# A change to a kernel

A Trainium2 kernel in raw Bass. Each change is traced through the code before it is run; then its result is given, and at the end why.

## The inputs

From the reference program:

~~~python
kernel_name = 'mk_flamingo_gated_d2_seqx_r4_4aa9a5'
~~~

The reference program's inputs, by name, type and shape:

~~~text
x: float32 [16, 256, 256]
ctx_768: float32 [16, 256, 192]
mask_BxS2_bk0: bool [16, 256]
g_xattn: float32 [2]
g_ffn: float32 [2]
L0_xattn_ln_x_g: float32 [192]
L0_xattn_ln_x_b: float32 [192]
L0_xattn_ln_l_g: float32 [256]
L0_xattn_ln_l_b: float32 [256]
L0_xattn_qn_g: float32 [64]
L0_xattn_kn_g: float32 [64]
L0_xattn_Wq: float32 [256, 256]
L0_xattn_Wkv: float32 [512, 192]
L0_xattn_Wlkv: float32 [512, 256]
L0_xattn_Wo: float32 [256, 256]
L0_xattn_bo: float32 [256]
L0_ffn_Wg: float32 [8, 256]
L0_ffn_W1: float32 [8, 352, 256]
L0_ffn_W2: float32 [8, 352, 256]
L0_ffn_W3: float32 [8, 256, 352]
L0_ffn_Ws1: float32 [352, 256]
L0_ffn_Ws2: float32 [352, 256]
L0_ffn_Ws3: float32 [256, 352]
L1_xattn_Wq: float32 [256, 256]
L1_xattn_bq: float32 [256]
L1_xattn_Wk: float32 [192, 256]
L1_xattn_bk: float32 [256]
L1_xattn_Wv: float32 [192, 256]
L1_xattn_bv: float32 [256]
L1_ffn_w_red: float32 [256, 16]
L1_ffn_wg: float32 [8, 16]
L1_ffn_W1: float32 [8, 256, 512]
L1_ffn_b1: float32 [8, 512]
L1_ffn_W2: float32 [8, 512, 256]
L1_ffn_b2: float32 [8, 256]
~~~

## The kernel

This version passes the check below. Parts that the changes do not touch are left out, as marked.

~~~python
import numpy as np
import concourse.bass as bass
from concourse import mybir
from contextlib import ExitStack
F32 = mybir.dt.float32
F16 = mybir.dt.float16
I32 = mybir.dt.int32
U32 = mybir.dt.uint32
U8 = mybir.dt.uint8
ALU = mybir.AluOpType
ACT = mybir.ActivationFunctionType
AX = mybir.AxisListType
ds = bass.ds
P = 128
B, S, C = 16, 256, 256
DC = 192
H, D = 4, 64
T = S // P
KC = C // P
NT = B * T
NTOK = B * S
E = 8
# ... lines 23 to 36 left out
class Chain:
    def __init__(self, eng, sem, base=0):
        self.eng, self.sem, self.base, self.n = eng, sem, base, 0
    def link(self, ins):
        self.n += 1
        ins.then_inc(self.sem, 1)
        self.eng.wait_ge(self.sem, self.base + self.n)
    def mark(self, ins):
        self.n += 1
        ins.then_inc(self.sem, 1)
    def wait(self):
        self.eng.wait_ge(self.sem, self.base + self.n)
# ... lines 49 to 56 left out
def program(nc, a, out):
    root = ExitStack()
    with root:
# ... lines 60 to 74 left out
        g["headsel"] = sb("head_select", [P, 2])
# ... lines 76 to 129 left out
def phase_constants(nc, a, g):
    with ExitStack() as c:
        sem = lambda n: phase_semaphore(nc, g, n)
        filled, chosen, gates_in, gates_done = sem("c_filled"), sem("c_chosen"), sem("c_gates_in"), sem("c_gates_done")
        graw = c.enter_context(nc.sbuf_tensor("gates_raw", [P, 4], F32))
        with nc.Block() as block:
# ... lines 136 to 144 left out
            def _(v):
# ... lines 146 to 149 left out
                v.memset(g["headsel"][:], 0.0).then_inc(filled, 1)
                v.wait_ge(filled, 1)
                v.memset(g["headsel"][0:D, 0:1], 1.0)
                v.memset(g["headsel"][D:P, 1:2], 1.0)
# ... lines 154 to 167 left out
def split_weights(nc, g, name, pieces):
    with ExitStack() as c:
        sem = lambda n: phase_semaphore(nc, g, n)
# ... lines 171 to 222 left out
def count(value):
    return max(value, 0) if isinstance(value, int) else value
def within(i, n):
    return not isinstance(i, int) or 0 <= i < n
def over_batches(eng, first, step, last=B - 3, peeled=4):
    for n in range(first, peeled):
        step(n, n % 2)
    end = peeled + (last + 1 - peeled) // 2 * 2
# ... lines 231 to 237 stand in the diff
        self.nc, self.g, self.K, self.SL, self.PR, self.RUN, self.rows, self.wg = nc, g, K, SL, PR, RUN, rows, wg
        sb = lambda n, s, d=F32: c.enter_context(nc.sbuf_tensor(f"{tag}_{n}", s, d))
        sem = lambda n: phase_semaphore(nc, g, f"{tag}_{n}")
        self.mv = sb("mean_var", [P, T, 2])
        self.st = sb("stats", [P, T, 6])
        self.rstd = sb("rstd", [P, T])
# ... lines 244 to 248 left out
        self.oh = [sb(f"onehot{k}", [P, T, E]) for k in range(K)]
# ... lines 250 to 254 left out
        self.slf = sb("slot_f", [P, T, K])
        self.idx = [sb(f"slot_idx{p}", [P, K, T], I32) for p in range(2)]
# ... lines 257 to 265 left out
        self.exp_ready = sem("exp_ready")
        self.assigned_ready = sem("assigned_ready")
        self.prefix_ready = sem("prefix_ready")
        self.idx_ready = sem("idx_ready")
        self.scattered = [sem(f"scattered{p}") for p in range(2)]
        self.stored = [sem(f"stored{p}") for p in range(2)]
# ... lines 272 to 278 stand in the diff
        ch.link(pool.tensor_tensor(self.rstd[:], self.mv[:, :, 1], self.g["epst"][:, 0:T], ALU.add))
        ch.mark(pool.tensor_tensor(self.rstd[:], self.rstd[:], self.g["mhalf"][:, 0:T], ALU.pow))
        ch.wait()
        pool.sem_inc(self.rstd_ready, 1)
    def vector_stats(self, v, n, x, ch):
        v.sem_inc(self.g["carried_v"], 1)
# ... lines 285 to 287 left out
        v.sem_inc(self.g["carried_v"], 1)
# ... lines 289 to 291 left out
    def vector_z(self, v, n, p, x, shared):
        v.wait_ge(self.rstd_ready, n + 1)
        v.wait_ge(self.scattered[p], count((n - p) * (8 * self.K * T)))
# ... lines 295 to 315 left out
    def pe_prefix(self, pe, n, bank):
        pe.wait_ge(self.assigned_ready, n + 1)
        g = self.g
        pe.matmul(bank[:, 0, :], g["triu"][:], self.A[:, 0, :], start=True, stop=True)
        pe.matmul(bank[:, 1, :], g["triu"][:], self.A[:, 1, :], start=True, stop=False)
        pe.matmul(bank[:, 1, :], g["ones"][:], self.A[:, 0, :], start=False, stop=True)
        pe.matmul(bank[:, 2, :], g["ones"][:], self.A[:, 0, :], start=True, stop=False)
        pe.matmul(bank[:, 2, :], g["ones"][:], self.A[:, 1, :], start=False, stop=True).then_inc(self.prefix_ready, 1)
# ... lines 324 to 326 left out
    def vector_choose(self, v, n, p, logits, ch):
# ... lines 328 to 331 left out
        for k in range(self.K):
# ... lines 333 to 337 left out
            if k == 0 and self.K == 2:
                ch.link(v.scalar_tensor_tensor(self.work[:], self.oh[0][:], -BIG, self.L[:], ALU.mult, ALU.add))
                src = self.work
        if self.K == 2:
            ch.link(v.tensor_tensor(self.A[:], self.oh[0][:], self.oh[1][:], ALU.add))
        else:
            ch.link(v.tensor_copy(self.A[:], self.oh[0][:]))
        v.sem_inc(self.assigned_ready, 1)
        ch.mark(v.tensor_tensor(self.d[:, :, 0:E], self.L[:], bc(self.m[0][:]), ALU.subtract))
# ... lines 347 to 353 stand in the diff
        ch.mark(v.tensor_copy(self.PR[:, ds(n * T, T), 0], self.sum[:]))
        if self.K == 2:
            ch.mark(v.tensor_tensor(self.PR[:, ds(n * T, T), 1], self.sum[:], self.ex[:, :, E], ALU.mult))
        v.wait_ge(self.prefix_ready, n + 1)
        ch.link(v.tensor_tensor(self.pos[:], prefix[:, 0:T, :], self.RUN[:].unsqueeze(1).to_broadcast([P, T, E]), ALU.add))
        ch.mark(v.tensor_tensor(self.RUN[:], self.RUN[:], prefix[:, T, :], ALU.add))
        for k in range(self.K):
            ch.link(v.tensor_tensor(self.eq[:], self.oh[k][:], self.pos[:], ALU.mult))
            ch.link(v.tensor_reduce(self.slf[:, :, k], self.eq[:], AX.X, ALU.add))
        ch.mark(v.tensor_copy(self.SL[:, ds(n * T, T), :], self.slf[:]))
        ch.link(v.tensor_copy(self.idx[p][:].rearrange("p k t -> p t k"), self.slf[:]))
        v.sem_inc(self.idx_ready, 1)
        assert ch.n == self.steps, ch.n
    def pool_scatter(self, pool, n, p):
        pool.wait_ge(self.idx_ready, n + 1)
        pool.sem_inc(self.g["carried"], 1)
        for k in range(self.K):
            for t in range(T):
                pool.indirect_dma_start(self.rows, bass.IndirectOffsetOnAxis(ap=self.idx[p][:, k, t:t + 1], axis=0),
                                        self.z[p][:, t, :], None).then_inc(self.scattered[p], 16)
    def finish(self, eng, shared):
        for p in range(2):
            eng.wait_ge(self.scattered[p], (B // 2) * self.K * T * 16)
            if shared:
                eng.wait_ge(self.stored[p], (B // 2) * 16)
def phase_attn0(nc, a, g):
    NS1 = DC - P
    with ExitStack() as c:
        sb = lambda n, s, d=F32: c.enter_context(nc.sbuf_tensor(f"a0_{n}", s, d))
        pb = lambda n: c.enter_context(nc.psum_tensor(f"a0_{n}", [P, 512], F32))
        sem = lambda n: phase_semaphore(nc, g, f"a0_{n}")
        wq, wo = sb("wq", [P, KC, C]), sb("wo", [P, KC, C])
        wl, wc = sb("wlkv", [P, KC, 2 * C]), sb("wkv", [P, 2, 2 * C])
# ... lines 387 to 390 left out
        gains, gmax, gneg = sb("gain_rows", [P, 2, D]), sb("gain_bound", [P, 1]), sb("gain_products", [P, D])
# ... lines 392 to 396 left out
        lT, cT = sb("lat_cols", [P, KC, S]), sb("ctx_cols", [P, 2, S])
        qs, sq = sb("q_tokens", [P, T * H, D]), sb("q_squares", [P, T * H, D])
        qn = sb("q_norm", [P, T, C])
        ksq = sb("k_squares", [P, 2, 512])
# ... lines 401 to 405 left out
        va = [sb(f"v_ones{p}", [P, 4, H, D + 1]) for p in range(2)]
        pm = [sb(f"probs{i}", [P, 4, S]) for i in range(2)]
        rs = sb("o_rsum", [P, T, H])
        on = sb("o_norm", [P, T, C])
        onT = sb("o_cols", [P, KC, S])
        xo = sb("x_mid", [P, T, C])
        RB = [pb("front0"), pb("front1")]
        TA, TB = pb("tail_cols"), pb("tail_rows")
        SC = [pb("scores0"), pb("scores1")]
        O = [pb("out0"), pb("out1")]
        rt = Route(nc, g, c, "r0", 2, g["SL0"], g["PR0"], g["RUN0"], g["z0"], wg)
# ... lines 417 to 419 left out
        proj_ready, freed_act, freed_dve = sem("proj_ready"), sem("proj_freed_act"), sem("proj_freed_dve")
        s1_ksq, s1_ssq, s1_ssk, s1_ss, s1_rq, s1_rr = (sem(f"s1_{x}") for x in ("ksq", "ssq", "ssk", "ss", "rq", "rr"))
        KSUM = TB[:, 256:256 + 16]
        s1_qn, s1_qturned, s1_qT = (sem(f"s1_{x}") for x in ("qn", "qturned", "qT"))
        scores, exps, pv = sem("scores"), sem("exps"), sem("pv")
        s2_on, s2_turned, s2_cols, s2_wo = (sem(f"s2_{x}") for x in ("on", "turned", "cols", "wo"))
# ... lines 426 to 428 left out
        loads = [(wq[:], a["wq0"].rearrange("(k p) f -> p k f", p=P)), (wo[:], a["wo0"].rearrange("(k p) f -> p k f", p=P)),
                 (wl[:], a["wlkv0"].rearrange("(k p) f -> p k f", p=P)),
# ... lines 431 to 433 left out
                 (gains[:, 0, :], a["qn"].rearrange("(o n) -> o n", o=1).to_broadcast([P, D])),
                 (gains[:, 1, :], a["kn"].rearrange("(o n) -> o n", o=1).to_broadcast([P, D])),
                 (masku[:], a["mask"])]
        small = [(lng[:, k:k + 1], a["ln_l_g"][k * P:(k + 1) * P]) for k in range(KC)] + \
# ... lines 438 to 440 left out
                [(gqk[h * D:(h + 1) * D, :], a["qn"]) for h in range(2)] + [(knraw[h * D:(h + 1) * D, :], a["kn"]) for h in range(2)]
        small = [(dst, src.rearrange("(p o) -> p o", o=1)) for dst, src in small]
        n_consts = 16 * (len(loads) + len(small))
        with nc.Block() as block:
            @block.sync
            def _(sp):
# ... lines 447 to 453 left out
                def store(m, p):
                    sp.wait_ge(rt.z_ready, m + 1)
                    sp.dma_start(g["z0"][ds(m * S + SHARED, S), :].rearrange("(t p) c -> p t c", p=P), rt.z[p][:]).then_inc(rt.stored[p], 16)
                def step(n, q):
                    if within(n + 3, B):
                        load(n + 3, 1 - q)
                    if within(n - 1, B):
                        store(n - 1, 1 - q)
                over_batches(sp, -3, step, B - 4)
                rt.finish(sp, True)
            @block.gpsimd
            def _(pool):
                def rstd(m):
                    ch = Chain(pool, p1, m * P1)
# ... lines 468 to 475 left out
                    pool.sem_inc(s1_rstd, 1)
                    assert ch.n == P1, ch.n
                def squares(m, p):
                    pool.wait_ge(s1_ssk, count(m))
                    for i in range(2):
                        pool.wait_ge(freed_act, 3 * m + 2 + i)
                        ins = pool.tensor_tensor(ksq[:, i, :], kT[p][:, i, :], kT[p][:, i, :], ALU.mult)
                    ins.then_inc(s1_ksq, 1)
# ... lines 484 to 491 left out
                def step(n, q):
                    if within(n + 2, B):
                        rstd(n + 2)
                    if within(n - 1, B):
                        rt.pool_rstd(pool, n - 1)
                    if within(n + 1, B):
# ... lines 498 to 511 stand in the diff
                    ins.then_inc(s1_cols, 1)
                    act.wait_ge(s1_turned, 2 * m + 2)
                    for k, (o, w) in enumerate(CTX_CHUNKS):
                        ins = act.activation(cT[0:w, k, :], RB[1][0:w, k * S:(k + 1) * S], ACT.Identity, bias=cnb[0:w, k:k + 1], scale=cng[0:w, k:k + 1])
# ... lines 516 to 526 stand in the diff
                    act.activation(qT[p][:].rearrange("p k s -> p (k s)"), RB[1][:], ACT.Copy, scale=gqk[:, 0:1]).then_inc(s1_qT, 1)
                def head(m, p, h):
                    for jp in range(2):
                        if jp == 0:
                            act.wait_ge(pv, count(4 * m + h - 1) if h else count(4 * m))
                        act.wait_ge(scores, 8 * m + 2 * h + jp + 1)
                        if h == 0 and jp == 0:
                            act.wait_ge(s1_rr, m + 1)
                        for j in range(2):
                            jt = jp + 2 * (1 - j)
                            b = maskf[:, ds(m, 1), jt] if jt < 2 else bias[:, 0:1]
                            act.activation(pm[h % 2][:, jt, :], SC[jp][:, j * S:(j + 1) * S], ACT.Exp, bias=b,
                                           scale=rr[p][:, jt * 4 + h:jt * 4 + h + 1]).then_inc(exps, 1)
# ... lines 540 to 543 left out
                def step(n, q):
                    core, front, tail = within(n, B), within(n + 1, B), within(n - 1, B)
                    if core:
                        head(n, q, 0)
                    if tail:
                        tail_cols(n - 1)
                    if front:
                        front_cols(n + 1)
                    if core:
                        head(n, q, 1)
                    if front:
                        front_qk(n + 1, 1 - q)
                    if core:
                        head(n, q, 2)
                    if tail:
                        rt.act_cols(act, n - 1, TA[:].rearrange("p (k s) -> p k s", k=KC))
                    if core:
                        head(n, q, 3)
                    if front:
                        front_q(n + 1, 1 - q)
                    if tail:
                        rt.act_exp(act, n - 1)
                over_batches(act, -1, step)
            @block.vector
            def _(v):
                v.wait_ge(consts_in, n_consts)
                ch = Chain(v, const_step)
                ch.link(v.scalar_tensor_tensor(gqk[:], gqk[:], D ** -0.5, knraw[:], ALU.mult, ALU.mult))
                ch.link(v.tensor_tensor(gneg[:], gains[:, 0, :], gains[:, 1, :], ALU.mult))
                ch.link(v.tensor_reduce(gmax[:], gneg[:], AX.X, ALU.max, apply_absolute_value=True))
                ch.link(v.tensor_scalar(bias[:], gmax[:], -(D ** 0.5), None, ALU.mult))
# ... lines 575 to 578 left out
                for p in range(2):
                    ch.mark(v.memset(va[p][:], 1.0))
                ch.wait()
                v.sem_inc(consts_ready, 3)
                chains = {}
                def pre_stats(m, p):
                    ch = chains["front"] = Chain(v, d0, m * D0)
# ... lines 586 to 591 left out
                    v.sem_inc(g["carried_v"], 1)
# ... lines 593 to 602 left out
                    ins.then_inc(s1_norm, 1)
                def front_squares(m, p):
                    ch = chains["front1"] = Chain(v, d1, m * D1)
                    v.wait_ge(freed_act, 3 * m + 1)
                    ch.link(v.tensor_tensor(sq[:], qs[:], qs[:], ALU.mult))
                    v.wait_ge(s1_rq, count(m))
                    ch.link(v.tensor_reduce(ss[:, 0:8], sq[:], AX.X, ALU.add))
# ... lines 610 to 625 stand in the diff
                def front_qn(m):
                    v.wait_ge(s1_qturned, count(m))
                    v.wait_ge(s1_rq, m + 1)
                    v.tensor_tensor(qn[:].rearrange("p t (h d) -> p (t h) d", d=D), qs[:], rq[:].unsqueeze(2).to_broadcast([P, 8, D]),
                                    ALU.mult).then_inc(s1_qn, 1)
                def tail_on(m):
                    ch = chains["tail"] = Chain(v, d2, m * D2)
                    v.wait_ge(pv, 4 * m + 4)
                    ov = [O[t][:, 0:H * (D + 1)].rearrange("p (h e) -> p h e", h=H) for t in range(T)]
                    for t in range(T):
                        ch.mark(v.reciprocal(rs[:, t, :], ov[t][:, :, D]))
                    ch.wait()
                    v.wait_ge(s2_turned, count(m))
                    for t in range(T):
                        ins = v.tensor_tensor(on[:, t, :].rearrange("p (h d) -> p h d", h=H), ov[t][:, :, 0:D],
                                              rs[:, t, :].unsqueeze(2).to_broadcast([P, H, D]), ALU.mult)
                    ins.then_inc(s2_on, 1)
                def tail_x1(m):
                    ch = chains["tail"]
                    xr = g["XR"][:, ds(m * T, T), :]
                    v.wait_ge(s2_wo, m + 1)
                    ch.link(v.scalar_tensor_tensor(xo[:], TB[:].rearrange("p (t c) -> p t c", t=T), g["gate"][:, 0:1], xr, ALU.mult, ALU.add))
                    ch.link(v.tensor_tensor(xr, xo[:], bo[:].unsqueeze(1).to_broadcast([P, T, C]), ALU.add))
                    assert ch.n == D2, ch.n
                    chains["route"] = Chain(v, rt.step, m * rt.steps)
                    rt.vector_stats(v, m, XRTile(g["XR"], m), chains["route"])
                def step(n, q):
                    front, tail = within(n + 1, B), within(n - 1, B)
# ... lines 654 to 659 stand in the diff
                        tail_x1(m)
                    if within(n + 2, B):
                        pre_norm(n + 2, q)
                    if tail:
# ... lines 664 to 676 stand in the diff
                pe.wait_ge(consts_ready, 2)
                ident = g["ident"]
                def turn(m):
                    pe.wait_ge(s1_norm, m + 1)
                    pe.wait_ge(freed_dve, count(2 * m))
                    for k in range(KC):
                        for t in range(T):
                            ins = pe.transpose(RB[0][:, k * S + t * P:k * S + (t + 1) * P], xn[:, t, k * P:(k + 1) * P], ident[:])
                    ins.then_inc(s1_turned, 1)
                    pe.wait_ge(s1_qT, count(m))
                    for t in range(T):
                        for k, (o, w) in enumerate(CTX_CHUNKS):
                            ins = pe.transpose(RB[1][0:w, k * S + t * P:k * S + (t + 1) * P], cn[:, t, o:o + w], ident[:])
                    ins.then_inc(s1_turned, 1)
                def project_qk(m):
                    pe.wait_ge(s1_cols, 2 * m + 1)
                    for t in range(T):
                        for k in range(KC):
                            ins = pe.matmul(RB[0][:, t * C:(t + 1) * C], lT[:, k, t * P:(t + 1) * P], wq[:, k, :], start=k == 0, stop=k == KC - 1)
                    ins.then_inc(proj_ready, 1)
                    pe.wait_ge(s1_cols, 2 * m + 2)
                    for i in range(2):
                        bank = RB[1 - i]
# ... lines 700 to 703 left out
                        for k in range(KC):
                            ins = pe.matmul(bank[:, S:2 * S], wl[:, k, i * P:(i + 1) * P], lT[:, k, :], start=k == 0, stop=k == KC - 1)
                        ins.then_inc(proj_ready, 1)
                def project_v_ctx(m):
                    pe.wait_ge(freed_act, 3 * m + 2)
                    for t in range(T):
# ... lines 710 to 726 stand in the diff
                    pe.wait_ge(s1_qn, m + 1)
                    for i in range(2):
                        for t in range(T):
                            ins = pe.transpose(RB[1][:, i * S + t * P:i * S + (t + 1) * P], qn[:, t, i * P:(i + 1) * P], ident[:])
                    ins.then_inc(s1_qturned, 1)
                def score(m, p, h):
                    lo = (h % 2) * D
                    for jp in range(2):
# ... lines 735 to 739 left out
                        for j in range(2):
                            jt = jp + 2 * (1 - j)
                            ins = pe.matmul(SC[jp][:, j * S:(j + 1) * S], kT[p][lo:lo + D, h // 2, jt * P:(jt + 1) * P],
                                            qT[p][lo:lo + D, h // 2, :], start=True, stop=True)
                        ins.then_inc(scores, 1)
                def products(m, p, h):
                    if h == 0:
                        pe.wait_ge(freed_dve, 2 * m + 2)
                        pe.wait_ge(s2_on, count(m))
                    pe.wait_ge(exps, 16 * m + 4 * h + 4)
                    for t in range(T):
                        for jt in range(4):
                            ins = pe.matmul(O[t][:, h * (D + 1):(h + 1) * (D + 1)], pm[h % 2][:, jt, t * P:(t + 1) * P], va[p][:, jt, h, :],
                                            start=jt == 0, stop=jt == 3)
                    ins.then_inc(pv, 1)
                def turn_o(m):
                    pe.wait_ge(rt.cols_ready, count(m))
# ... lines 757 to 761 left out
                def project_o(m):
                    pe.wait_ge(rt.idx_ready, count(m))
                    pe.wait_ge(s2_cols, m + 1)
                    for t in range(T):
                        for k in range(KC):
                            ins = pe.matmul(TB[:, t * C:(t + 1) * C], onT[:, k, t * P:(t + 1) * P], wo[:, k, :], start=k == 0, stop=k == KC - 1)
                    ins.then_inc(s2_wo, 1)
                def step(n, q):
                    core, front, tail = within(n, B), within(n + 1, B), within(n - 1, B)
# ... lines 771 to 776 stand in the diff
                        turn(f)
                    if core:
                        score(n, q, 1)
                        products(n, q, 0)
                    if tail:
                        project_o(m)
                    if front:
                        project_qk(f)
                    if core:
                        score(n, q, 2)
                        products(n, q, 1)
                    if tail:
                        rt.pe_turn(pe, m, 1 - q, TA[:].rearrange("p (k s) -> p k s", k=KC))
                    if core:
# ... lines 791 to 809 stand in the diff
        self.xr, self.n = xr, n
    def __getitem__(self, k):
        _, t, _ = k
        return self.xr[:, ds(self.n * T + t, 1), :].rearrange("p o c -> p (o c)")
def phase_table(nc, a, g, layer):
    RUN, routed, dummy, zd = ((g["RUN0"], ROUTED0, DUMMY0, g["z0"]), (g["RUN1"], ROUTED1, DUMMY1, g["z1"]))[layer]
    tiles = TILES0 if layer == 0 else ROUTED1
    E1 = E + 1
    with ExitStack() as c:
        sb = lambda n, s, d=F32: c.enter_context(nc.sbuf_tensor(f"t{layer}_{n}", s, d))
        sem = lambda n: phase_semaphore(nc, g, f"t{layer}_{n}")
# ... lines 821 to 823 left out
        cnt, more = sb("count", [P, E]), sb("more", [P, E, NT])
        nt, before, upto, base = sb("tiles_of", [P, E]), sb("tiles_before", [P, E1]), sb("tiles_upto", [P, E1]), sb("base", [P, E1])
        ge, lt = sb("after_first", [P, routed, E1]), sb("before_last", [P, routed, E1])
        row, ex, runi = sb("row", [P, tiles]), sb("ex", [P, tiles]), sb("run_int", [P, E], I32)
        iotas, step, run_ready, padded = sem("iotas"), sem("step"), sem("run_ready"), sem("padded")
        K = 2 - layer
        SL = g[f"SL{layer}"][:].rearrange("p n k -> p (n k)")
        slf, sel, less, dbase = sb("slots", [P, NT * K]), sb("slot_after", [P, NT * K, E]), sb("slot_less", [P, NT * K]), sb("base_steps", [P, E])
        with nc.Block() as block:
# ... lines 833 to 838 left out
            def _(v):
                ch = Chain(v, step)
                tt = v.tensor_tensor
                ch.link(v.tensor_copy(runi[:], RUN[:]))
                v.sem_inc(run_ready, 1)
# ... lines 844 to 878 left out
                full = [P, NT * K, E]
# ... lines 880 to 892 left out
def over_tiles(eng, step, n):
    for s in range(-3, 8):
        step(s, s % 4)
    end = 8 + (n - 3 - 8) // 4 * 4
    with eng.Fori(8, end - 3, 4) as s:
        for q in range(4):
            step(s + q, q)
    for s in range(end, n + 3):
        step(s, s % 4)
def phase_experts(nc, a, g, layer):
    if layer == 0:
        tiles, F, zd, yd, EW = TILES0, F0, g["z0"], g["y0"], E + 1
        wh, wl, uh, ul, NF = g["w13h"], g["w13l"], g["w2h"], g["w2l"], 2
        chunks = F0_CHUNKS
    else:
        tiles, F, zd, yd, EW = ROUTED1, F1, g["z1"], g["y1"], E
        wh, wl, uh, ul, NF = g["v1h"], g["v1l"], g["v2h"], g["v2l"], 1
# ... lines 910 to 913 left out
    with ExitStack() as c:
        sb = lambda n, s, d=F32: c.enter_context(nc.sbuf_tensor(f"e{layer}_{n}", s, d))
        pb = lambda n: c.enter_context(nc.psum_tensor(f"e{layer}_{n}", [P, 512], F32))
        sem = lambda n: phase_semaphore(nc, g, f"e{layer}_{n}")
# ... lines 918 to 934 left out
        with nc.Block() as block:
            @block.sync
            def _(sp):
                def step(s, q):
                    i, p = s + 3, (q + 3) % NZ
                    if within(i, tiles):
# ... lines 941 to 944 left out
                    if within(i, tiles):
# ... lines 946 to 951 left out
            def _(pe):
                pe.wait_ge(blank, 1)
                def step(s, q):
                    i, p = s + 1, (q + 1) % 2
                    if within(i, tiles):
# ... lines 957 to 963 left out
                    if within(i, tiles):
# ... lines 965 to 967 left out
                        for k in range(KC):
                            for x, w in ((xh, wh), (xh, wl), (xl, wh)):
# ... lines 970 to 975 left out
                    if within(i, tiles):
# ... lines 977 to 985 left out
                    if within(i, tiles):
# ... lines 987 to 993 left out
            def _(act):
                def step(s, q):
                    i, p = s + 1, (q + 1) % 2
                    if within(i, tiles):
# ... lines 998 to 1001 left out
                    if within(i, tiles):
# ... lines 1003 to 1011 left out
                    if within(i, tiles) and layer == 0:
# ... lines 1013 to 1016 left out
                    if within(i, tiles):
# ... lines 1018 to 1022 left out
            def _(v):
                v.memset(HT[:], 0.0).then_inc(blank, 1)
                def step(s, q):
                    i, p = s + 1, (q + 1) % 2
                    if within(i, tiles):
# ... lines 1028 to 1031 left out
                    if within(i, tiles):
# ... lines 1033 to 1042 left out
                    if within(i, tiles) and layer == 1:
# ... lines 1044 to 1048 left out
                    if within(i, tiles):
# ... lines 1050 to 1055 left out
def phase_attn1(nc, a, g):
    with ExitStack() as c:
        sb = lambda n, s, d=F32: c.enter_context(nc.sbuf_tensor(f"a1_{n}", s, d))
        pb = lambda n: c.enter_context(nc.psum_tensor(f"a1_{n}", [P, 512], F32))
        sem = lambda n: phase_semaphore(nc, g, f"a1_{n}")
# ... lines 1061 to 1071 left out
        lT, cT = sb("x_cols", [P, KC, S]), sb("ctx_cols", [P, 2, S])
# ... lines 1073 to 1079 left out
        SC, PT, O, R = pb("scores"), pb("prob_turn"), pb("out"), pb("route")
        rt = Route(nc, g, c, "r1", 1, g["SL1"], g["PR1"], g["RUN1"], g["z1"], wg)
# ... lines 1082 to 1085 left out
        proj_ready, freed_act, freed_dve = sem("proj_ready"), sem("proj_freed_act"), sem("proj_freed_dve")
        scored, maxed, expd, p_turned, p_cols, pv = (sem(x) for x in ("scored", "maxed", "expd", "p_turned", "p_cols", "pv"))
# ... lines 1088 to 1096 left out
        with nc.Block() as block:
            @block.sync
            def _(sp):
# ... lines 1100 to 1107 left out
                def step(n, q):
                    if within(n + 4, B):
                        load_y(n + 4, q)
                    if within(n + 3, B):
                        load_ctx(n + 3, 1 - q)
                over_batches(sp, -4, step, B - 5)
                rt.finish(sp, False)
            @block.gpsimd
            def _(pool):
                pool.wait_ge(wg_norms, 1)
                pool.tensor_tensor(wnorm[:], wnorm[:], g["mhalf"][0:E, 0:1], ALU.pow).then_inc(wg_norms, 1)
                def fetch(n, p):
                    pool.wait_ge(slots_ready, n + 1)
                    pool.sem_inc(g["carried"], 1)
# ... lines 1122 to 1124 left out
                def rstd(m):
                    ch = Chain(pool, p1, m * P1)
# ... lines 1127 to 1129 left out
                    pool.sem_inc(s1_rstd, 1)
                    assert ch.n == P1
                def step(n, q):
                    if within(n - 1, B):
                        rt.pool_rstd(pool, n - 1)
                    if within(n + 2, B):
# ... lines 1136 to 1143 stand in the diff
                act.wait_ge(consts_ready, 1)
                def columns(m):
                    act.wait_ge(proj_ready, count(3 * m))
                    act.wait_ge(s1_turned, m + 1)
                    act.activation(lT[:].rearrange("p k s -> p (k s)"), BT[:], ACT.Copy)
                    for k, (o, w) in enumerate(CTX_CHUNKS):
                        ins = act.activation(cT[0:w, k, :], BC[0:w, k * S:(k + 1) * S], ACT.Copy)
                    ins.then_inc(s1_cols, 1)
                def bias_qk(m, p):
                    act.wait_ge(scored, count(m - 1))
                    for i, (dst, b) in enumerate(((qT, bq), (kT, bk))):
                        act.wait_ge(proj_ready, 3 * m + 1 + i)
# ... lines 1156 to 1164 left out
                def prob_columns(n):
                    act.wait_ge(pv, count(n))
                    act.wait_ge(p_turned, n + 1)
                    act.activation(pT[:].rearrange("p j s -> p (j s)"), PT[:], ACT.Copy).then_inc(p_cols, 1)
                def step(n, q):
                    core, front, tail = within(n, B), within(n + 1, B), within(n - 1, B)
                    if front:
                        columns(n + 1)
                    if core:
                        exps(n)
                    if tail:
                        rt.act_cols(act, n - 1, O[:].rearrange("p (k s) -> p k s", k=KC))
                    if core:
                        prob_columns(n)
                    if front:
                        bias_qk(n + 1, 1 - q)
                    if tail:
                        rt.act_exp(act, n - 1)
                over_batches(act, -1, step)
            @block.vector
            def _(v):
                v.wait_ge(consts_in, n_consts)
                ch = Chain(v, cstep)
# ... lines 1188 to 1190 left out
                v.sem_inc(wg_norms, 1)
                v.wait_ge(wg_norms, 2)
                ch.link(v.tensor_scalar(wg1[:], wg1[:], wnorm[:, 0:1], None, ALU.mult))
                v.sem_inc(consts_ready, 1)
                v.wait_ge(wg_turned, 1)
                ch.link(v.tensor_copy(wgn[:], R[0:16, 0:E]))
                v.sem_inc(consts_ready, 1)
                v.wait_ge(wg_turned, 2)
                ch.link(v.tensor_copy(wg[:].rearrange("p k e -> p (k e)"), R[:, 16:16 + KC * E]))
                v.sem_inc(consts_ready, 1)
                chains = {}
# ... lines 1202 to 1205 left out
                def pre_x2(m, p):
                    ch = Chain(v, d1, m * D1)
# ... lines 1208 to 1215 left out
                    v.sem_inc(s1_x2, 1)
# ... lines 1217 to 1220 left out
                    v.sem_inc(g["carried_v"], 1)
# ... lines 1222 to 1224 left out
                    assert ch.n == D1, ch.n
# ... lines 1226 to 1232 left out
                def bias_v(m, p):
                    v.wait_ge(pv, count(m - 1))
                    v.wait_ge(proj_ready, 3 * m + 3)
                    v.tensor_tensor(vt[p][:], PJ[0][:].rearrange("p (t c) -> p t c", t=T), bv[:].unsqueeze(1).to_broadcast([P, T, C]), ALU.add).then_inc(freed_dve, 1)
# ... lines 1237 to 1240 left out
                def tail_x3(m):
                    ch = Chain(v, d2, m * D2)
# ... lines 1243 to 1245 left out
                    v.wait_ge(pv, m + 1)
                    xr = XRTile(g["XR"], m)
                    for t in range(T):
                        ch.mark(v.scalar_tensor_tensor(xr[:, t, :], O[:, t * C:(t + 1) * C], rs[:, t:t + 1], xr[:, t, :], ALU.mult, ALU.add))
                    ch.wait()
                    assert ch.n == D2, ch.n
                    chains["route"] = Chain(v, rt.step, m * rt.steps)
                    rt.vector_stats(v, m, xr, chains["route"])
# ... lines 1254 to 1259 stand in the diff
                        maxima(n)
                    if within(n + 2, B):
                        pre_x2(n + 2, q)
                    if tail:
                        rt.vector_z(v, m, 1 - q, XRTile(g["XR"], m), False)
                    if within(n + 4, B):
                        slots(n + 4, q)
                    if within(n + 2, B):
                        pre_norm(n + 2)
                    if front:
# ... lines 1270 to 1276 stand in the diff
                ident = g["ident"]
                pe.wait_ge(consts_ready, 1)
                pe.transpose(R[0:16, 0:E], wg1[:], ident[0:E, 0:E]).then_inc(wg_turned, 1)
                pe.wait_ge(consts_ready, 2)
                for k in range(KC):
                    ins = pe.matmul(R[:, 16 + k * E:16 + (k + 1) * E], w_red[:, k * P:(k + 1) * P], wgn[:], start=True, stop=True)
# ... lines 1283 to 1295 left out
                def project_qk(m):
                    pe.wait_ge(s1_cols, m + 1)
                    pe.wait_ge(freed_dve, count(m))
                    for i in range(KC):
                        for k in range(KC):
                            ins = pe.matmul(PJ[0][:, i * S:(i + 1) * S], wq[:, k, i * P:(i + 1) * P], lT[:, k, :], start=k == 0, stop=k == KC - 1)
                    ins.then_inc(proj_ready, 1)
# ... lines 1303 to 1306 left out
                    ins.then_inc(proj_ready, 1)
                def project_v(m):
# ... lines 1309 to 1312 left out
                    ins.then_inc(proj_ready, 1)
# ... lines 1314 to 1327 left out
                def products(n, p):
                    pe.wait_ge(rt.cols_ready, count(n))
                    pe.wait_ge(freed_dve, n + 1)
                    pe.wait_ge(p_cols, n + 1)
                    for t in range(T):
                        for j in range(T):
                            ins = pe.matmul(O[:, t * C:(t + 1) * C], pT[:, j, t * P:(t + 1) * P], vt[p][:, j, :], start=j == 0, stop=j == T - 1)
                    ins.then_inc(pv, 1)
# ... lines 1336 to 1341 stand in the diff
                        score(n, q)
                    if front:
                        project_qk(n + 1)
                    if tail:
                        rt.pe_turn(pe, m, 1 - q, O[:].rearrange("p (k s) -> p k s", k=KC))
                    if core:
                        turn_probs(n)
                    if front:
                        project_v(n + 1)
                    if tail:
                        pe.wait_ge(rt.idx_ready, count(m))
# ... lines 1353 to 1360 stand in the diff
        sb = lambda n, s, d=F32: c.enter_context(nc.sbuf_tensor(f"o_{n}", s, d))
        sem = lambda n: phase_semaphore(nc, g, f"o_{n}")
        NB = 4
        prs = sb("scaled_probs", [P, NT])
        idx = [sb(f"slots{p}", [P, 1, T], I32) for p in range(NB)]
        y = [sb(f"y{p}", [P, T, C]) for p in range(NB)]
# ... lines 1367 to 1370 left out
        with nc.Block() as block:
# ... lines 1372 to 1398 left out
            def _(pool):
                with pool.Fori(0, B - NB + 1, NB) as n:
                    for p in range(NB):
                        pool.wait_ge(slots_ready, n + p + 1)
                        pool.sem_inc(g["carried"], 1)
# ... lines 1404 to 1452 left out
~~~

## The check

Each version is built for the chip and then run in the instruction-level simulator with its race detector on. The run must end, and the outputs must be finite and agree with the reference within bounds. A version can fail by a data race, a semaphore race, a deadlock, NaN or inf, wrong values, a read of memory that it has not written, or a refusal by the build. The simulator fills memory that was never written with NaN and refuses most reads of bytes that still belong to an earlier tile.

## Change 1, to the kernel above

~~~diff
--- before.py
+++ after.py
@@ -231,7 +231,7 @@
     with eng.Fori(peeled, end - 1, 2) as n:
         step(n, 0)
         step(n + 1, 1)
-    for n in range(end, B + 1):
+    for n in range(end, B + 2):
         step(n, n % 2)
 class Route:
     def __init__(self, nc, g, c, tag, K, SL, PR, RUN, rows, wg):
@@ -272,7 +272,7 @@
         self.step = sem("route_step")
         self.pool_step = sem("route_pool_step")
         self.steps = 29 if K == 2 else 20
-        self.zsteps = 6
+        self.chosen_steps = 17 if K == 2 else 11
     def pool_rstd(self, pool, n):
         ch = Chain(pool, self.pool_step, n * 2)
         pool.wait_ge(self.stats_ready, n + 1)
@@ -347,7 +347,10 @@
         ch.mark(v.tensor_tensor(self.d[:, :, E], self.m[self.K - 1][:], self.m[0][:], ALU.subtract))
         ch.wait()
         v.sem_inc(self.shifted_ready, 1)
-    def vector_slots(self, v, n, p, prefix, ch):
+        assert ch.n == self.chosen_steps, ch.n
+    def vector_slots(self, v, n, p, prefix):
+        ch = Chain(v, self.step, n * self.steps)
+        ch.n = self.chosen_steps
         v.wait_ge(self.exp_ready, n + 1)
         ch.link(v.tensor_reduce(self.sum[:], self.ex[:, :, 0:E], AX.X, ALU.add))
         ch.link(v.reciprocal(self.sum[:], self.sum[:]))
@@ -498,14 +501,14 @@
                         squares(n + 1, 1 - q)
                         q_scales(n + 1)
                         k_scales(n + 1, 1 - q)
-                    if within(n - 1, B):
-                        rt.pool_scatter(pool, n - 1, 1 - q)
+                    if within(n - 2, B):
+                        rt.pool_scatter(pool, n - 2, q)
                 over_batches(pool, -2, step)
             @block.scalar
             def _(act):
                 act.wait_ge(consts_ready, 1)
                 def front_cols(m):
-                    act.wait_ge(proj_ready, count(5 * m))
+                    act.wait_ge(s1_ssk, count(m))
                     act.wait_ge(s1_turned, 2 * m + 1)
                     for k in range(KC):
                         ins = act.activation(lT[:, k, :], RB[0][:, k * S:(k + 1) * S], ACT.Identity, bias=lnb[:, k:k + 1], scale=lng[:, k:k + 1])
@@ -516,11 +519,11 @@
                     ins.then_inc(s1_cols, 1)
                 def front_qk(m, p):
                     act.wait_ge(s1_qn, count(m))
-                    act.wait_ge(proj_ready, 5 * m + 1)
+                    act.wait_ge(proj_ready, 4 * m + 1)
                     act.activation(qs[:].rearrange("p h d -> p (h d)"), RB[0][:], ACT.Copy).then_inc(freed_act, 1)
                     act.wait_ge(scores, count(8 * (m - 1)))
                     for i in range(2):
-                        act.wait_ge(proj_ready, 5 * m + 2 + i)
+                        act.wait_ge(proj_ready, 4 * m + 2 + i)
                         act.activation(kT[p][:, i, :], RB[1 - i][:], ACT.Copy).then_inc(freed_act, 1)
                 def front_q(m, p):
                     act.wait_ge(s1_qturned, m + 1)
@@ -610,16 +613,12 @@
                     ch.mark(v.tensor_scalar(ss[:, 0:8], ss[:, 0:8], 1.0 / D, 1e-16, ALU.mult, ALU.max))
                     ch.wait()
                     v.sem_inc(s1_ssq, 1)
-                def front_v(m, p):
-                    v.wait_ge(pv, count(4 * (m - 1)))
-                    for i in range(2):
-                        v.wait_ge(proj_ready, 5 * m + 4 + i)
-                        v.tensor_copy(va[p][:, 2 * i:2 * i + 2, :, 0:D].rearrange("p j h d -> p (j h) d"),
-                                      RB[1 - i][:].rearrange("p (x d) -> p x d", d=D)).then_inc(freed_dve, 1)
+                def front_v(m, p, i):
+                    v.tensor_copy(va[p][:, 2 * i:2 * i + 2, :, 0:D].rearrange("p j h d -> p (j h) d"),
+                                  RB[1 - i][:].rearrange("p (x d) -> p x d", d=D)).then_inc(freed_dve, 1)
                 def front_sums(m):
                     ch = chains["front1"]
                     v.wait_ge(s1_rr, count(m))
-                    v.wait_ge(s1_ssk, m + 1)
                     ch.link(v.tensor_scalar(ss[:, 8:24], KSUM, 1.0 / D, 1e-16, ALU.mult, ALU.max))
                     v.sem_inc(s1_ss, 1)
                     assert ch.n == D1, ch.n
@@ -654,6 +653,8 @@
                     m = n - 1
                     if tail:
                         tail_on(m)
+                    if within(n - 2, B):
+                        rt.vector_slots(v, n - 2, q, TB[:, 128:128 + (T + 1) * E].rearrange("p (t e) -> p t e", t=T + 1))
                     if within(n + 2, B):
                         pre_stats(n + 2, q)
                     if tail:
@@ -664,13 +665,15 @@
                         rt.vector_z(v, m, 1 - q, XRTile(g["XR"], m), True)
                     if front:
                         front_squares(n + 1, 1 - q)
-                        front_v(n + 1, 1 - q)
+                        v.wait_ge(pv, count(4 * n))
+                        v.wait_ge(proj_ready, 4 * n + 8)
+                        front_v(n + 1, 1 - q, 0)
                         front_qn(n + 1)
+                        v.wait_ge(s1_ssk, n + 2)
+                        front_v(n + 1, 1 - q, 1)
                         front_sums(n + 1)
                     if tail:
                         rt.vector_choose(v, m, 1 - q, TB[:, 0:T * E].rearrange("p (t e) -> p t e", t=T), chains["route"])
-                    if tail:
-                        rt.vector_slots(v, m, 1 - q, TB[:, 128:128 + (T + 1) * E].rearrange("p (t e) -> p t e", t=T + 1), chains["route"])
                 over_batches(v, -2, step)
             @block.tensor
             def _(pe):
@@ -710,17 +713,16 @@
                         for k, (o, w) in enumerate(CTX_CHUNKS):
                             ins = pe.matmul(RB[1][:, t * C:(t + 1) * C], cT[0:w, k, t * P:(t + 1) * P], wc[0:w, k, C:2 * C], start=k == 0, stop=k == 1)
                     ins.then_inc(proj_ready, 1)
-                def project_v_lat(m):
+                def project_v_lat_key_sums(m):
                     pe.wait_ge(freed_act, 3 * m + 3)
                     for t in range(T):
                         for k in range(KC):
-                            ins = pe.matmul(RB[0][:, t * C:(t + 1) * C], lT[:, k, t * P:(t + 1) * P], wl[:, k, C:2 * C], start=k == 0, stop=k == KC - 1)
-                    ins.then_inc(proj_ready, 1)
-                def key_sums(m):
-                    pe.wait_ge(s1_ksq, m + 1)
-                    for jt in range(4):
-                        for i in range(2):
-                            ins = pe.matmul(KSUM[:, jt * 4 + i * 2:jt * 4 + i * 2 + 2], ksq[:, i, jt * P:(jt + 1) * P], g["headsel"][:], start=True, stop=True)
+                            pe.matmul(RB[0][:, t * C:(t + 1) * C], lT[:, k, t * P:(t + 1) * P], wl[:, k, C:2 * C], start=k == 0, stop=k == KC - 1)
+                            if t == 0 and k == 0:
+                                pe.wait_ge(s1_ksq, m + 1)
+                            jt = t * KC + k
+                            for i in range(2):
+                                ins = pe.matmul(KSUM[:, jt * 4 + i * 2:jt * 4 + i * 2 + 2], ksq[:, i, jt * P:(jt + 1) * P], g["headsel"][:], start=True, stop=True)
                     ins.then_inc(s1_ssk, 1)
                 def turn_q(m):
                     pe.wait_ge(freed_dve, 2 * m + 1)
@@ -771,6 +773,8 @@
                     m, f, fq = n - 1, n + 1, 1 - q
                     if core:
                         score(n, q, 0)
+                    if within(n - 2, B):
+                        rt.pe_prefix(pe, n - 2, TB[:, 128:128 + (T + 1) * E].rearrange("p (t e) -> p t e", t=T + 1))
                     if tail:
                         turn_o(m)
                     if front:
@@ -791,19 +795,15 @@
                         score(n, q, 3)
                     if front:
                         project_v_ctx(f)
+                    if core:
+                        products(n, q, 2)
                     if tail:
                         rt.pe_logits(pe, m, TB[:, 0:T * E].rearrange("p (t e) -> p t e", t=T))
                     if front:
-                        key_sums(f)
-                    if core:
-                        products(n, q, 2)
-                    if front:
-                        project_v_lat(f)
+                        project_v_lat_key_sums(f)
                         turn_q(f)
                     if core:
                         products(n, q, 3)
-                    if tail:
-                        rt.pe_prefix(pe, m, TB[:, 128:128 + (T + 1) * E].rearrange("p (t e) -> p t e", t=T + 1))
                 over_batches(pe, -1, step)
 class XRTile:
     def __init__(self, xr, n):
@@ -1136,8 +1136,8 @@
                         rstd(n + 2)
                     if within(n + 4, B):
                         fetch(n + 4, q)
-                    if within(n - 1, B):
-                        rt.pool_scatter(pool, n - 1, 1 - q)
+                    if within(n - 2, B):
+                        rt.pool_scatter(pool, n - 2, q)
                 over_batches(pool, -4, step, B - 5)
             @block.scalar
             def _(act):
@@ -1254,6 +1254,8 @@
                 def step(n, q):
                     core, front, tail = within(n, B), within(n + 1, B), within(n - 1, B)
                     m = n - 1
+                    if within(n - 2, B):
+                        rt.vector_slots(v, n - 2, q, R[:, 128:128 + (T + 1) * E].rearrange("p (t e) -> p t e", t=T + 1))
                     if tail:
                         tail_x3(m)
                     if core:
@@ -1270,7 +1272,6 @@
                         bias_v(n + 1, 1 - q)
                     if tail:
                         rt.vector_choose(v, m, 1 - q, R[:, 0:T * E].rearrange("p (t e) -> p t e", t=T), chains["route"])
-                        rt.vector_slots(v, m, 1 - q, R[:, 128:128 + (T + 1) * E].rearrange("p (t e) -> p t e", t=T + 1), chains["route"])
                 over_batches(v, -4, step, B - 5)
             @block.tensor
             def _(pe):
@@ -1336,6 +1337,8 @@
                 def step(n, q):
                     core, front, tail = within(n, B), within(n + 1, B), within(n - 1, B)
                     m = n - 1
+                    if within(n - 2, B):
+                        rt.pe_prefix(pe, n - 2, R[:, 128:128 + (T + 1) * E].rearrange("p (t e) -> p t e", t=T + 1))
                     if front:
                         turn(n + 1, 1 - q)
                     if core:
@@ -1353,8 +1356,6 @@
                         rt.pe_logits(pe, m, R[:, 0:T * E].rearrange("p (t e) -> p t e", t=T))
                     if core:
                         products(n, q)
-                    if tail:
-                        rt.pe_prefix(pe, m, R[:, 128:128 + (T + 1) * E].rearrange("p (t e) -> p t e", t=T + 1))
                 over_batches(pe, -1, step)
 def phase_out(nc, a, g, out):
     with ExitStack() as c:
~~~

### Trace

1. Hunks in order:
- `over_batches`: the tail loop runs to n = 17.
- `Route`: `zsteps` goes, `chosen_steps` 17/11 comes.
- `vector_slots`: builds its own chain on `rt.step`.
- attn0 pool: the scatter moves from n-1 to n-2, parity q.
- attn0 scalar: `front_cols` waits `s1_ssk`; `proj_ready` is scaled 4 per batch.
- attn0 vector: `front_v` is split, the `s1_ssk` wait moves, `vector_slots` moves to n-2.
- attn0 tensor: key sums (TB 256:272) are interleaved with the latent V projection (RB[0]); products 2 and `pe_prefix` (TB 128:152) move.
- attn1: scatter, slots (bank R) and prefix are delayed in the same way.

2. Trip counts. With `last`=13, `end` = 4+10//2*2 = 14; the loop covers 4..13 and the tail 14..17. For `last`=12 or 11, `end` is 12. In the loop `within` is always true, and n-2 runs from 2 up to at most 11. The peeled trips n=2,3 do batches 0,1. At n=16, batch 15 is chosen and 14 slotted; at n=17 only batch 15 is slotted, prefixed and scattered. In sync, n=17 gives `within(16, B)` false, so there is no extra store. All 16 batches occur once.

3. Chain counts. Slots for K=2: two links, two marks, pos, RUN, four for the k loop, SL, idx = 12; 29-12 = 17. For K=1: 2+1+2+2+2 = 9; 20-9 = 11. Both constants agree with the total that the passing code asserted. At step n, slots(n-2) starts from (n-2)*29+17 and ends at (n-1)*29. `tail_x1(n-1)` begins its chain with base (n-1)*29 afterwards, and in attn1 `tail_x3` also follows. No chain overlaps.

4. Is `zsteps` read elsewhere? No printed line reads it; the body of `vector_z` is partly left out, so this cannot be settled there.

5. Delayed state. Slots(n-2) reads `oh`, `ex` and `sum` before choose(n-1) later in the same Vector step. `act_exp(n-1)` needs `shifted_ready`, incremented by that choose, so `ex` survives. `A` is overwritten by choose(n-1) only after slots(n-2) passed `v.wait_ge(self.prefix_ready, n + 1)`, so PE has finished reading it. `d` is overwritten after slots waited `exp_ready`. Parity: n-2 has the parity q, so `idx[q]` and `z[q]` are the right pair.

6. Can `z` or `idx` be overwritten before the scatter has read it? `vector_z(m)` waits for `(m - p) * 8*K*T`, that is every scatter of that parity through m-2. For m=4, p=0, K=2, T=2 this is 128 = two scatters of 4 DMAs × 16. Scatter(m-2) stands in Pool step m, while `vector_z(m)` stands in Vector step m+1. Slots(m) follows `vector_z(m)`, so `idx[p]` is protected by the same wait. The scatter's `idx_ready` wait for n-1 is met early in Vector step n. Since scatter(m) follows slots(m), increments of two uses of one parity are not in flight together.

7. `proj_ready`. `project_qk` gives 1+2 and `project_v_ctx` gives 1: four per batch. `front_qk` waits 4m+1, 4m+2, 4m+3. For f=n+1, 4n+8 = 4f+4: at n=-1 this is 4, at n=13 it is 60. All agree. The latent V projection is signalled only by `s1_ssk`, on the last key-sum matmul, issued after the last RB[0] matmul. The Trainium skill's tensor-engine page states that MATMULs start and complete in program order, so `s1_ssk` covers RB[0] as well. `front_cols` waiting `s1_ssk >= m` therefore releases both `lT` and, as an earlier reader, `cT`.

8. Interleaved groups. `jt = t * KC + k` takes 0,1,2,3, each with i=0,1, filling 16 columns. Does `start=True` in TB break the open RB[0] group? The Trainium skill's PSUM page says first_mm clears bits in only the bank it writes, times the quadrants. RB[0] and TB are different tensors of a full bank (`[P, 512]` F32), so the RB[0] sum survives. Logits in TB 0:16 are already complete and bits, not data, are cleared.

9. Bank collisions on TB. Within step n, PE writes prefix(n-2), `project_o(n-1)`, logits(n-1), KSUM(n+1).
- Prefix waits `assigned_ready`, which comes after choose copied its logits and after `front_sums(n)` on the Vector chain.
- `project_o` waits `idx_ready >= n-1`; slots(n-2) increments that after its linked pos read and marked RUN read have both been waited for.
- Logits follow z columns, hence `tail_x1`'s read (their exact waits are left out).
- KSUM: Vector between `tail_x1` and `v.wait_ge(s1_ssk, n + 2)` reads SBUF and RB, not TB. Choose comes after that wait, so KSUM writes never meet the logits read. With no front, no KSUM exists.
- At n=0 there is no tail: KSUM(1) waits `s1_ksq >= 2`, and Pool runs that after `k_scales(0)`; the `s1_ss` wait in it is left out, but that ordering is untouched by the diff.

10. RB banks. `front_v(…,0)` reads RB[1] after 4f+4; PE meanwhile writes RB[0], having waited `freed_act` 3f+3. `turn_q` overwrites RB[1] after `freed_dve` 2f+1, which is the i=0 copy, still first. `front_v(…,1)` reads RB[0] after `s1_ssk >= f+1`; the next `turn` waits `freed_dve` 2m, covering both copies. The `pv` wait now stands once ahead of both `va[p]` writes.

11. Is there a cycle among the engines? PE stops inside the V projection for `s1_ksq`. Pool's `squares(f)` needs `freed_act` 3f+3 and `s1_ssk >= f`, both earlier. Pool before it needs `stats_ready` from `tail_x1`, fed by `project_o`, earlier on PE. `turn_q` needs `s1_qn`; `front_qn` stands before Vector's `s1_ssk` wait and needs only `rq`, which Pool makes after squares. So PE, Pool and Vector each wait backwards. Products 2 wait `exps` 16n+12, from head 2, which precedes `act_cols`; that in turn needs `pe_turn`, earlier on PE than score 3. Head 3 needs `pv` 4n+2, from products 1. No cycle appears.

12. PE's early `pe_prefix(n-2)` waits for choose in Vector step n-1, whose inputs are logits and key sums of PE step n-1. Slots(n-2) then waits `exp_ready` from scalar step n-1. At n=2 batch 0 was chosen at n=1; at n=17 batch 15 was chosen at n=16. `project_o(n-1)` after it finds slots ahead of `tail_x1` on Vector. This closes forwards.

13. attn1, bank R. Prefix(n-2) opens PE step n, slots(n-2) opens Vector step n, and `pe.wait_ge(rt.idx_ready, count(m))` guards logits(n-1) against the prefix still being read. Choose has copied logits before `assigned_ready` lets prefix write R. `fetch(n+4)` ahead of the scatter needs Vector `slots(n+4)` of the same step, which follows `vector_z(n-1)`; that waits only on scatter(n-3), issued in Pool step n-1. No loop.

14. Weighing: the riskiest new access is `front_v(…,1)` reading RB[0] with no increment of its own on the projection; `v.wait_ge(s1_ssk, n + 2)` with in-order matmul completion closes it. The TB share is closed by the same wait together with `idx_ready`. What remains is the removed `zsteps` and left-out waits. The forecast is a pass.

Verdict before the run: it passes the check (chance of passing: 84 in 100).

### Result

The version passed the check.

## Why change 1 passed

A near version failed with a semaphore race:

~~~text
SemaphoreRace: PE (I-2787) increments semaphore 130:a0_proj_ready from 4 to 5 and is not ordered after DVE (I-1561)'s wait for it >= 4, which can be met by PE (I-2772) (incremented it to 4) and also by this update: on hardware the wait may pass after either.
~~~

From that version to this one (the hunks that bear on the fault; 12 others are left out):

~~~diff
--- before.py
+++ after.py
@@ -506,5 +509,5 @@
                 act.wait_ge(consts_ready, 1)
                 def front_cols(m):
-                    act.wait_ge(proj_ready, count(5 * m))
+                    act.wait_ge(s1_ssk, count(m))
                     act.wait_ge(s1_turned, 2 * m + 1)
                     for k in range(KC):
@@ -517,9 +520,9 @@
                 def front_qk(m, p):
                     act.wait_ge(s1_qn, count(m))
-                    act.wait_ge(proj_ready, 5 * m + 1)
+                    act.wait_ge(proj_ready, 4 * m + 1)
                     act.activation(qs[:].rearrange("p h d -> p (h d)"), RB[0][:], ACT.Copy).then_inc(freed_act, 1)
                     act.wait_ge(scores, count(8 * (m - 1)))
                     for i in range(2):
-                        act.wait_ge(proj_ready, 5 * m + 2 + i)
+                        act.wait_ge(proj_ready, 4 * m + 2 + i)
                         act.activation(kT[p][:, i, :], RB[1 - i][:], ACT.Copy).then_inc(freed_act, 1)
                 def front_q(m, p):
@@ -611,14 +614,10 @@
                     ch.wait()
                     v.sem_inc(s1_ssq, 1)
-                def front_v(m, p):
-                    v.wait_ge(pv, count(4 * (m - 1)))
-                    for i in range(2):
-                        v.wait_ge(proj_ready, 5 * m + 4 + i)
-                        v.tensor_copy(va[p][:, 2 * i:2 * i + 2, :, 0:D].rearrange("p j h d -> p (j h) d"),
-                                      RB[1 - i][:].rearrange("p (x d) -> p x d", d=D)).then_inc(freed_dve, 1)
+                def front_v(m, p, i):
+                    v.tensor_copy(va[p][:, 2 * i:2 * i + 2, :, 0:D].rearrange("p j h d -> p (j h) d"),
+                                  RB[1 - i][:].rearrange("p (x d) -> p x d", d=D)).then_inc(freed_dve, 1)
                 def front_sums(m):
                     ch = chains["front1"]
                     v.wait_ge(s1_rr, count(m))
-                    v.wait_ge(s1_ssk, m + 1)
                     ch.link(v.tensor_scalar(ss[:, 8:24], KSUM, 1.0 / D, 1e-16, ALU.mult, ALU.max))
                     v.sem_inc(s1_ss, 1)
@@ -665,11 +666,13 @@
                     if front:
                         front_squares(n + 1, 1 - q)
-                        front_v(n + 1, 1 - q)
+                        v.wait_ge(pv, count(4 * n))
+                        v.wait_ge(proj_ready, 4 * n + 8)
+                        front_v(n + 1, 1 - q, 0)
                         front_qn(n + 1)
+                        v.wait_ge(s1_ssk, n + 2)
+                        front_v(n + 1, 1 - q, 1)
                         front_sums(n + 1)
                     if tail:
                         rt.vector_choose(v, m, 1 - q, TB[:, 0:T * E].rearrange("p (t e) -> p t e", t=T), chains["route"])
-                    if tail:
-                        rt.vector_slots(v, m, 1 - q, TB[:, 128:128 + (T + 1) * E].rearrange("p (t e) -> p t e", t=T + 1), chains["route"])
                 over_batches(v, -2, step)
             @block.tensor
@@ -722,5 +725,4 @@
                                 ins = pe.matmul(KSUM[:, jt * 4 + i * 2:jt * 4 + i * 2 + 2], ksq[:, i, jt * P:(jt + 1) * P], g["headsel"][:], start=True, stop=True)
                     ins.then_inc(s1_ssk, 1)
-                    pe.sem_inc(proj_ready, 1)
                 def turn_q(m):
                     pe.wait_ge(freed_dve, 2 * m + 1)
~~~

The easiest place to break was the end of the latent V projection, interleaved with the key sums: `front_v(n + 1, 1 - q, 1)` reads RB[0], whose matmuls carry no increment of their own. `ins.then_inc(s1_ssk, 1)` sits on the last key-sum matmul, issued after the last RB[0] matmul. The Trainium skill's tensor-engine page has matmuls complete in program order, so `v.wait_ge(s1_ssk, n + 2)` covers RB[0] and KSUM.

The near version followed that matmul with `pe.sem_inc(proj_ready, 1)`, a fifth increment per batch. The message names it going from 4 to 5 while DVE's wait for `>= 4` can be met by I-2772 or by it; in that code the wait is `5 * m + 4 + i` at m=0, i=0. The deciding rule lies behind the message: a wait that one increment meets, and that a further increment ordered neither after the wait nor after the increments that the wait counted can also meet, is refused. The skill's PSUM page gives a likely reason: a sequencer-only increment can fire before earlier engine work completes. The starting kernel also went from 4 to 5, but with `ins.then_inc(proj_ready, 1)` on a matmul; matmul order likely protected it.

The passing version deletes the bare increment: four per batch, all attached to matmuls on the printed lines, and `4 * n + 8` equals 4f+4 for f = n+1.

On a chip. No chip run of this version is shown, and a pass in the simulator leaves that open.

The trace in hindsight. The forecast was right. Steps 7 and 10 decided it: four `proj_ready` increments per batch, with `s1_ssk` covering RB[0] by matmul order.

Step 11 is false in "needs only `rq`": `front_qn` also has `v.wait_ge(s1_qturned, count(m))`, met by the preceding batch's `turn_q`, so no cycle follows. Step 13 is false in "waits only on scatter(n-3)": `vector_z` also has `v.wait_ge(self.rstd_ready, n + 1)`, served by `pool_rstd(n - 1)` earlier in the same Pool step.

Steps 4, 9 and 13 lean on left-out lines (the `vector_z` body, the logits waits and copy, the `s1_ss` wait). The pass settles for the simulator that none of them hides a fault there, including a remaining use of `zsteps`.

To carry over. When a projection is interleaved with other matmuls and a completion count is dropped, check that each remaining semaphore increment sits on the last producing matmul or a later one, not on a separate `sem_inc` with no covering wait or drain before it, and recount every wait on that semaphore per batch.
